# A change to a kernel

A Trainium2 kernel in raw Bass. Each change is traced through the code before it is run; then its result is given, and at the end why.

## The inputs

From the reference program:

~~~python
kernel_name = 'mk_decoder_preln_d4_seqx_r8_3357f6'
~~~

The reference program's inputs, by name, type and shape:

~~~text
x: float32 [8, 128, 128]
ctx_1024: float32 [8, 128, 128]
mask_BxSxS2_bf0: bool [8, 128, 128]
L0_attn_Wq: float32 [128, 1024]
L0_attn_Wkv: float32 [128, 64]
L0_attn_null_kv: float32 [64]
L0_attn_Wout: float32 [1024, 128]
L0_xattn_Wk: float32 [128, 128]
L0_xattn_bk: float32 [128]
L0_xattn_Wq: float32 [128, 128]
L0_xattn_bq: float32 [128]
L0_xattn_Wv: float32 [128, 128]
L0_xattn_bv: float32 [128]
L0_xattn_W1: float32 [128, 512]
L0_xattn_b1: float32 [512]
L0_xattn_W2: float32 [512, 128]
L0_xattn_b2: float32 [128]
L0_ffn_w_gate: float32 [512, 128]
L0_ffn_w_up: float32 [512, 128]
L0_ffn_w_down: float32 [128, 512]
L1_attn_in_proj_w: float32 [644, 128]
L1_attn_conv_w: float32 [384, 4]
L1_attn_conv_b: float32 [384]
L1_attn_init_states: float32 [4, 64, 64]
L1_attn_dt_bias: float32 [4]
L1_attn_A_log: float32 [4]
L1_attn_D: float32 [4]
L1_attn_norm_w: float32 [256]
L1_attn_out_proj_w: float32 [128, 256]
L1_xattn_wq_w: float32 [128, 128]
L1_xattn_wq_b: float32 [128]
L1_xattn_wk_w: float32 [128, 128]
L1_xattn_wk_b: float32 [128]
L1_xattn_wv_w: float32 [128, 128]
L1_xattn_wv_b: float32 [128]
L1_xattn_wo_w: float32 [128, 128]
L1_xattn_wo_b: float32 [128]
L1_ffn_router_scale: float32 [128]
L1_ffn_router_w: float32 [128, 8]
L1_ffn_gating_w: float32 [8, 2, 256, 128]
L1_ffn_linear_w: float32 [8, 256, 128]
L1_ffn_per_expert_scale: float32 [8]
L2_attn_Wq: float32 [128, 768]
L2_attn_Wk: float32 [128, 768]
L2_attn_Wv: float32 [128, 1536]
L2_attn_Wg: float32 [128, 1536]
L2_attn_Wo: float32 [1536, 128]
L2_attn_conv_q: float32 [768, 4]
L2_attn_conv_k: float32 [768, 4]
L2_attn_conv_v: float32 [1536, 4]
L2_attn_Wgk: float32 [128, 12]
L2_attn_Wb: float32 [128, 12]
L2_attn_b_b: float32 [12]
L2_attn_A_log: float32 [12]
L2_attn_dt_bias: float32 [12]
L2_attn_g_norm_weight: float32 [128]
L2_xattn_w_q: float32 [128, 128]
L2_xattn_b_q: float32 [128]
L2_xattn_w_k: float32 [128, 128]
L2_xattn_b_k: float32 [128]
L2_xattn_w_v: float32 [128, 128]
L2_xattn_b_v: float32 [128]
L2_xattn_w_o: float32 [128, 128]
L2_xattn_b_o: float32 [128]
L2_ffn_router_w: float32 [64, 128]
L2_ffn_correction_bias: float32 [64]
L2_ffn_up_w: float32 [64, 128, 64]
L2_ffn_down_w: float32 [64, 64, 128]
L2_ffn_shared_up_w: float32 [128, 256]
L2_ffn_shared_down_w: float32 [256, 128]
L3_attn_w_r: float32 [128, 128]
L3_attn_w_k: float32 [128, 128]
L3_attn_w_v: float32 [128, 128]
L3_attn_w_g: float32 [128, 128]
L3_attn_w_o: float32 [128, 128]
L3_attn_time_maa_k: float32 [128]
L3_attn_time_maa_v: float32 [128]
L3_attn_time_maa_r: float32 [128]
L3_attn_time_maa_g: float32 [128]
L3_attn_time_decay: float32 [16]
L3_attn_time_faaaa: float32 [16]
L3_attn_ln_g: float32 [128]
L3_attn_ln_b: float32 [128]
L3_xattn_Wq: float32 [128, 128]
L3_xattn_Wk: float32 [128, 128]
L3_xattn_Wv: float32 [128, 128]
L3_xattn_Wo: float32 [128, 128]
L3_ffn_W1: float32 [8, 128, 512]
L3_ffn_b1: float32 [8, 512]
L3_ffn_W2: float32 [8, 512, 128]
L3_ffn_b2: float32 [8, 128]
L3_ffn_Wr: float32 [128, 8]
L3_ffn_br: float32 [8]
~~~

## The kernel

This version passes the check below. Parts that the changes do not touch are left out, as marked.

~~~python
import numpy as np
import concourse.bass as bass
from concourse import mybir
F32 = mybir.dt.float32
BF16 = mybir.dt.bfloat16
U8 = mybir.dt.uint8
ALU = mybir.AluOpType
ACT = mybir.ActivationFunctionType
X = mybir.AxisListType.X
B, T, D = 8, 128, 128
H, HD = 16, 8
TOK = B * T
HALF = 512
# ... lines 14 to 21 left out
def pipeline(engine, step, per, lag, units=None):
# ... lines 23 to 55 left out
def bc(ap, axis, n):
    a = ap.unsqueeze(axis)
    shape = list(a.shape)
    shape[axis] = n
    return a.to_broadcast(shape)
def rows_of(ap, n):
    return ap.rearrange("p (a b) -> p a b", a=n)
def layer_norm(nc, g, st, loads, awaited):
    norm = Norm(nc, g, st, name="first_")
    with nc.Block() as block:
# ... lines 66 to 83 left out
        def _(act):
            for half in range(2):
                norm.keep(act, half, g.bank[half])
# ... lines 87 to 91 left out
def turn_context(nc, g, loads):
    with Stage(nc, "context") as st:
        ctx = st.sb("ctx", [T, B, D])
        loaded, turned = st.sem("loaded"), st.sem("turned")
        with nc.Block() as block:
# ... lines 97 to 113 left out
            def _(act):
                for half in range(2):
                    act.wait_ge(turned, half + 1)
                    nc.scalar.activation(g.ctxT[:, half * HALF:(half + 1) * HALF], g.bank[half][:], ACT.Copy)
            @block.vector
            def _(dve):
# ... lines 120 to 124 left out
                nc.vector.tensor_reduce(g.in_group[:], g.const["head"].rearrange("p (i r) -> p r i", r=4), X, ALU.add)
# ... lines 126 to 132 left out
class Norm:
    def __init__(self, nc, g, st, ahead=False, name="norm_"):
        self.nc, self.g = nc, g
        name = "ahead_" if ahead else name
        (self.var_ready, self.rstd_ready, self.h_ready, self.turned, self.hT_kept) = (
            st.sem(name + s) for s in ("var_ready", "rstd_ready", "h_ready", "turned", "hT_kept"))
        self.stats, self.moments, self.var, self.rstd, self.power = g.norm_scratch
        self.rooted, self.scaled, self.kept = 0, 0, 0
        if not ahead:
# ... lines 142 to 147 stand in the diff
            return
        for n in range(4 * half, 4 * half + 4):
            nc.vector.bn_stats(self.stats[:, n, :], g.x[:, n, :])
        dve.drain()
        for n in range(4 * half, 4 * half + 4):
            nc.vector.bn_aggr(self.moments[:, n, :], self.stats[:, n, :])
        dve.drain()
        b = slice(4 * half, 4 * half + 4)
        nc.vector.tensor_scalar(self.var[:, b], self.moments[:, b, 1], eps, None, ALU.add).then_inc(self.var_ready, 1)
    def invert(self, pool, half):
        if half < self.rooted:
            return
        b = slice(4 * half, 4 * half + 4)
        pool.wait_ge(self.var_ready, half + 1 - self.rooted)
        self.nc.gpsimd.tensor_tensor(self.rstd[:, b], self.var[:, b], self.power[:, b], ALU.pow).then_inc(self.rstd_ready, 1)
    def scale(self, dve, half):
        nc, g = self.nc, self.g
        if half < self.scaled:
            return
        if half >= self.rooted:
            dve.wait_ge(self.rstd_ready, half + 1 - self.rooted)
        for n in range(4 * half, 4 * half + 4):
            nc.vector.tensor_scalar(g.h[:, n, :], g.x[:, n, :], self.moments[:, n, 0:1], self.rstd[:, n:n + 1],
                                    ALU.subtract, ALU.mult).then_inc(self.h_ready, 1)
    def turn(self, pe, half, bank):
        if half < self.kept:
            return
        for j in range(4):
            if half >= self.scaled:
                pe.wait_ge(self.h_ready, 4 * (half - self.scaled) + j + 1)
            last = self.nc.tensor.transpose(bank[:, j * T:(j + 1) * T], self.g.h[:, 4 * half + j, :], self.g.ident)
        last.then_inc(self.turned, 1)
    def await_turned(self, engine, half):
        if half >= self.kept:
            engine.wait_ge(self.turned, half + 1 - self.kept)
    def keep(self, act, half, bank):
        if half < self.kept:
            return
        self.await_turned(act, half)
        self.nc.scalar.activation(self.g.hT[:, half * HALF:(half + 1) * HALF], bank[:], ACT.Copy).then_inc(self.hT_kept, 1)
    def await_kept(self, engine, half):
        if half >= self.kept:
            engine.wait_ge(self.hT_kept, half + 1 - self.kept)
def multi_query_attention(nc, g, w, st):
    NH, DH, Q = 16, 64, 4
    UNITS = B * NH // Q
    SCALE = DH ** -0.5
    W = T + 2
    norm, ahead = Norm(nc, g, st), Norm(nc, g, st, ahead=True)
    qT, kvT, kv = st.sb("qT", [128, NH // 2, TOK]), st.sb("kvT", [128, B, W]), st.sb("kv", [T, B, DH])
    causal, null_wide = st.sb("causal", [T, W], BF16), st.sb("null_wide", [128, T])
    top, shift, sums, inv = (st.sb(s, [T, 4, Q]) for s in ("top", "shift", "sums", "inv"))
    p, pT, oT = st.sb("p", [T, 4, Q, W]), st.sb("pT", [T, 3, Q * T]), st.sb("oT", [128, 4, 2 * T])
    (made, kept_act, kept_dve, null_ready, null_done, scored, shifted, exped, inverted, normed, turned, pT_kept_act,
     pT_kept_dve, mixed, oT_kept, projected, added) = (
        st.sem(s) for s in ("made", "kept_act", "kept_dve", "null_ready", "null_done", "scored", "shifted", "exped",
                            "inverted", "normed", "turned", "pT_kept_act", "pT_kept_dve", "mixed", "oT_kept",
                            "projected", "added"))
    bank = g.bank
# ... lines 207 to 223 left out
        j, half = (Q0.index(i), 0) if i in Q0 else (Q1.index(i), 1)
# ... lines 225 to 230 left out
    with nc.Block() as block:
# ... lines 232 to 235 left out
        def _(pool):
# ... lines 237 to 245 left out
            for m in range(UNITS):
                pool.wait_ge(inverted, m + 1)
                nc.gpsimd.tensor_tensor(p[:, m % 4, :, 0:T], p[:, m % 4, :, 0:T], bc(inv[:, m % 4, :], 2, T),
                                        ALU.mult).then_inc(normed, 1)
# ... lines 250 to 252 left out
        def _(pe):
            def make(i, lhsT, half):
                if i >= 4:
                    await_kept(pe, i - 4)
                nc.tensor.matmul(part(i)[:], lhsT, g.hT[:, half * HALF:(half + 1) * HALF], start=True, stop=True).then_inc(made, 1)
            def make_queries(i):
                j, half = (Q0.index(i), 0) if i in Q0 else (Q1.index(i), 1)
                make(i, w["wq"][:, j * 128:(j + 1) * 128], half)
            def make_values(i, half):
                await_kept(pe, i - 4)
                for j in range(4):
                    b = 4 * half + j
                    last = nc.tensor.matmul(part(i)[:, j * DH:(j + 1) * DH], g.hT[:, b * T:(b + 1) * T],
                                            w["wkv2"][:, 0:DH], start=True, stop=True)
                last.then_inc(made, 1)
            def scores(s):
# ... lines 269 to 279 left out
                if s >= 3:
                    pe.wait_ge(exped, s - 2)
# ... lines 282 to 290 left out
                last.then_inc(scored, 1)
            def turn(m):
                pe.wait_ge(normed, m + 1)
                if m >= 1:
                    await_pT(pe, m - 1)
                for i in range(Q):
                    last = nc.tensor.transpose(tps[:, i * T:(i + 1) * T], p[:, m % 4, i, 0:T], g.ident)
                last.then_inc(turned, 1)
            def mix(m):
                await_pT(pe, m)
                if m >= 1:
                    pe.wait_ge(oT_kept, m)
                if m >= 3:
                    pe.wait_ge(added, (m - 1) // 2)
# ... lines 305 to 308 left out
            def project(h):
                pe.wait_ge(oT_kept, min(2 * h + 3, UNITS))
                if h >= 1:
                    pe.wait_ge(added, h)
                for m in (2 * h, 2 * h + 1):
                    for j in range(2):
                        pair = 2 * (m % 4) + j
                        last = nc.tensor.matmul(out_bank, oT[:, m % 4, j * T:(j + 1) * T],
                                                w["wout"][:, pair * D:(pair + 1) * D],
                                                start=(m % 2 == 0 and j == 0), stop=(m % 2 == 1 and j == 1))
                last.then_inc(projected, 1)
# ... lines 320 to 344 left out
            for s in range(2, UNITS + 6):
# ... lines 346 to 353 left out
                if s == 32:
                    pe.wait_ge(exped, 30)
                    ahead.turn(pe, 0, bank[4])
        @block.scalar
        def _(act):
            def keep_hT(half):
                act.wait_ge(norm.turned, half + 1)
                nc.scalar.activation(g.hT[:, half * HALF:(half + 1) * HALF], part(3 * half)[:], ACT.Copy).then_inc(kept_act, 1)
            def keep_queries(i):
                act.wait_ge(made, MADE.index(i) + 1)
                nc.scalar.activation(queries(i), part(i)[:], ACT.Copy).then_inc(kept_act, 1)
            def weigh(s):
# ... lines 366 to 369 left out
                for a in range(2):
                    for j in range(2):
                        i = 2 * a + j
                        last = nc.scalar.activation(p[:, s % 4, i, 0:T + 1], bank[k + a][:, j * W:j * W + T + 1], ACT.Exp,
                                                    bias=shift[:, s % 4, i:i + 1], scale=SCALE,
                                                    accum_out=sums[:, s % 4, i:i + 1])
                last.then_inc(exped, 1)
# ... lines 377 to 401 left out
        def _(dve):
            def keep_keys(i, half):
                dve.wait_ge(made, MADE.index(i) + 1)
                nc.vector.tensor_copy(keys(half), rows_of(part(i)[:], 4)).then_inc(kept_dve, 1)
            def keep_queries(i):
                dve.wait_ge(made, MADE.index(i) + 1)
                nc.vector.tensor_copy(queries(i), part(i)[:]).then_inc(kept_dve, 1)
            def keep_values(i, half):
                dve.wait_ge(made, MADE.index(i) + 1)
                nc.vector.tensor_tensor(kv[:, 4 * half:4 * half + 4, :], rows_of(part(i)[:, 0:4 * DH], 4),
                                        bc(w["null_row"][:, 0:DH], 1, 4), ALU.subtract).then_inc(kept_dve, 1)
            def find_shift(s):
                dve.wait_ge(scored, s + 1)
                nc.vector.tensor_reduce(top[:, s % 4, :].rearrange("p (a j) -> p a j", a=2), both_banks(s), X, ALU.max)
                dve.drain()
                nc.vector.tensor_scalar(shift[:, s % 4, :], top[:, s % 4, :], -SCALE, None, ALU.mult).then_inc(shifted, 1)
            def invert(m):
                dve.wait_ge(exped, m + 1)
                nc.vector.reciprocal(inv[:, m % 4, :], sums[:, m % 4, :]).then_inc(inverted, 1)
# ... lines 421 to 425 left out
            def keep_mixed(m):
# ... lines 427 to 429 left out
                nc.vector.tensor_copy(oT[:, m % 4, :], oT_bank).then_inc(oT_kept, 1)
            def add(h):
                dve.wait_ge(projected, h + 1)
                nc.vector.tensor_tensor(g.x[:, h // 2, :], g.x[:, h // 2, :], out_bank, ALU.add).then_inc(added, 1)
            norm.take_moments(dve, 0)
            norm.take_moments(dve, 1)
            norm.scale(dve, 0)
            norm.scale(dve, 1)
            keep_keys(KV0, 0)
# ... lines 439 to 441 left out
            keep_queries(Q0[1])
            keep_queries(Q0[3])
            keep_values(VAL0, 0)
            find_shift(0)
            keep_queries(Q0[5])
            keep_queries(Q0[7])
            find_shift(1)
            invert(0)
            keep_keys(KV1, 1)
            keep_queries(Q1[1])
            keep_queries(Q1[3])
            invert(1)
            keep_queries(Q1[5])
            keep_queries(Q1[7])
            keep_values(VAL1, 1)
            for s in range(2, UNITS + 6):
# ... lines 458 to 463 left out
                if 2 <= s - 1 < UNITS:
                    invert(s - 1)
                if 0 <= s - 4 < UNITS:
                    keep_mixed(s - 4)
                if s == 24:
                    dve.drain()
                    ahead.take_moments(dve, 0)
                if s == 29:
                    dve.wait_ge(norm.turned, 2)
# ... lines 473 to 480 stand in the diff
    ks, values = st.sb("ks", [128, 4, TOK]), st.sb("values", [T, B, H, 4 * HD])
    shift, kT, minus = st.sb("shift", [128, 4]), st.sb("kT", [128, HALF]), st.sb("minus", [128, 4, T])
    slots = values[:].rearrange("p b (j s) (t d) -> p (b j) (s t) d", s=2, d=HD)[:, :, 0::5, :]
    counters = values[:].rearrange("p b (j s) d -> p (b j) (s d)", s=2)[:, :, 2 * HD::4 * HD + 1]
    qT, oT = st.sb("qT", [128, TOK]), st.sb("oT", [128, TOK])
# ... lines 486 to 503 stand in the diff
        return t[:, half * HALF:(half + 1) * HALF]
    with nc.Block() as block:
        @block.sync
        def _(sp):
            start_loads(sp, st.loads, [])
        @block.gpsimd
        def _(pool):
            if mask_source is not None:
                pool.wait_ge(g.mask_loaded, 16)
# ... lines 513 to 526 stand in the diff
            nc.gpsimd.memset(counters[:, 32:64, :], 1.0).then_inc(cleared, 1)
            pool.wait_ge(kT_kept, 1)
            nc.gpsimd.tensor_tensor(ks[:, :, HALF:TOK], bc(kT[:], 1, 4), bc(g.in_group[:], 2, HALF),
                                    ALU.mult).then_inc(k_kept_too, 1)
            if last_bias:
                pool.wait_ge(norm.h_ready, 4 * (2 - norm.scaled))
                nc.gpsimd.tensor_tensor(g.x[:], g.x[:], bc(w["bo"], 1, B), ALU.add).then_inc(biased, 1)
            if carries:
# ... lines 535 to 542 stand in the diff
                    b = 4 * half + j
                    last = nc.tensor.matmul(v_bank[half][:, j * D:(j + 1) * D], g.ctxT[:, b * T:(b + 1) * T], w["wv"],
                                            start=False, stop=True, skip_group_check=True)
# ... lines 546 to 557 stand in the diff
                if n >= 1:
                    pe.wait_ge(topT_kept, n)
                if n >= 3:
                    pe.wait_ge(raw_kept, n - 2)
                if n >= 4:
                    pe.wait_ge(oT_kept, n - 3)
                if mask is not None:
                    if n == 0 and mask_source is not None:
                        pe.wait_ge(mask_ready, 1)
                    for i in range(G):
                        nc.tensor.matmul(score[i][:], g.ident_bf[:], bc(mask(n), 1, 4), start=True, stop=False)
                for i in range(G):
                    rows = slice(32 * i, 32 * i + 32)
                    nc.tensor.matmul(score[i][:], qT[rows, n * T:(n + 1) * T], ks[rows, :, n * T:(n + 1) * T],
                                     start=mask is None, stop=True).then_inc(scored, 1)
            def flip_scores(n):
# ... lines 574 to 586 stand in the diff
                                         skip_group_check=True)
                for r in range(4):
                    for i in range(G):
                        rows = slice(32 * i, 32 * i + 32)
                        nc.tensor.matmul(flip[i][:, r * T:(r + 1) * T], ks[rows, r, n * T:(n + 1) * T],
                                         qT[rows, n * T:(n + 1) * T], start=(mask is None and r == 0), stop=False,
                                         skip_group_check=True)
                for r in range(4):
                    for i in range(G):
                        rows = slice(32 * i, 32 * i + 32)
                        last = nc.tensor.matmul(flip[i][:, r * T:(r + 1) * T], minus[rows, r, :], topT[rows, :],
# ... lines 598 to 600 left out
            def mix_values(n):
                pe.wait_ge(exped, G * (n + 1))
# ... lines 603 to 607 left out
                            h = 8 * R + 2 * j + s
                            last = nc.tensor.matmul(mix[32 * j:32 * j + 32, R * T:(R + 1) * T], values[:, n, h, :],
                                                    pT[:, n % 2, h, :], start=(s == 0), stop=(s == 1))
                last.then_inc(mixed, 1)
            def turn_out(n):
                pe.wait_ge(normed, n + 1)
                if n + 3 < B:
                    pe.wait_ge(topped, G * (n + 3) + 2)
                nc.tensor.transpose(o_bank, o[:].rearrange("p m s d -> p (m s d)"), g.ident).then_inc(o_turned, 1)
            def turn_top(n):
                pe.wait_ge(topped, G * (n + 1))
# ... lines 619 to 626 stand in the diff
                if n + 1 < B:
                    pe.wait_ge(exped, G * (n + 1) + 1)
                for R in range(2):
                    last = nc.tensor.transpose(turned_bank[:, R * T:(R + 1) * T], raw[:, R, :], g.ident)
                last.then_inc(turned, 1)
# ... lines 632 to 653 stand in the diff
                    scores(k)
                if 0 <= k - 1 < B:
# ... lines 656 to 679 stand in the diff
            def keep_values(half):
                act.wait_ge(cleared, half + 1)
                act.wait_ge(v_made, half + 1)
                nc.scalar.activation(slots[:, 32 * half:32 * half + 32], v_bank[half][:].rearrange("p (m s d) -> p m s d", s=2, d=HD),
                                     ACT.Copy).then_inc(v_kept, 1)
            def weigh(n, banks):
                if n >= 2:
                    act.wait_ge(mixed, n - 1)
                for i in banks:
                    act.wait_ge(flipped, G * n + i + 1)
                    nc.scalar.activation(pT[:, n % 2, 4 * i:4 * i + 4, :], rows_of(flip[i][:], 4), ACT.Exp,
                                         scale=scale).then_inc(exped, 1)
            def keep_out(n):
                act.wait_ge(o_turned, n + 1)
                nc.scalar.activation(oT[:, n * T:(n + 1) * T], o_bank, ACT.Copy).then_inc(oT_kept, 1)
            def keep_raw(n):
                act.wait_ge(mixed, n + 1)
# ... lines 697 to 728 stand in the diff
                for i in range(G):
                    dve.wait_ge(scored, G * n + i + 1)
                    nc.vector.tensor_reduce(top[:, 32 * i:32 * i + 32:HD], rows_of(score[i][:], 4), X,
                                            ALU.max).then_inc(topped, 1)
            def keep_top(n):
                dve.wait_ge(top_turned, n + 1)
                nc.vector.tensor_copy(topT[:], top_bank).then_inc(topT_kept, 1)
            def normalise(n):
# ... lines 737 to 740 left out
                nc.vector.tensor_tensor(o[:], heads[:, :, 0:2 * HD].rearrange("p m (s d) -> p m s d", s=2),
                                        bc(inv[:], 3, HD), ALU.mult).then_inc(normed, 1)
            def add(n):
                if n == 0 and last_bias:
# ... lines 745 to 769 stand in the diff
def cross_attention(nc, g, w, st):
    small_head_attention(nc, g, w, st, HD ** -0.5, g.ctxT, out_weight=w["wo"])
def masked_cross_attention(nc, g, w, st):
    mask = st.sb("mask", [T, B, T], BF16)
    small_head_attention(nc, g, w, st, HD ** -0.5, g.ctxT, lambda n: mask[:, n, :], (mask, g.mask8), out_weight=w["wo"])
def attention_with_mlp(nc, g, w, st):
    NJ = 4
    bank = g.bank
    oT, hid = small_head_attention(nc, g, w, st, 1.0, g.hT, lambda n: g.shifted_bf[:, 0, :])
    up, kept, down = st.sem("up"), st.sem("kept"), st.sem("down")
    ahead = Norm(nc, g, st, ahead=True)
    ternary = TernaryWeights(nc, g, st)
    with nc.Block() as block:
        @block.gpsimd
        def _(pool):
            ahead.invert(pool, 0)
        @block.tensor
        def _(pe):
            for m in range(2 * NJ):
                j, half = m % NJ, m // NJ
                if m >= 6:
                    pe.wait_ge(kept, m - 5)
                if m == 5:
                    ternary.average(pe, bank[7])
                nc.tensor.matmul(bank[m % 6][:], w["w1"][:, j * 128:(j + 1) * 128],
                                 oT[:, half * HALF:(half + 1) * HALF], start=True, stop=True).then_inc(up, 1)
            for b in range(B):
                if b % 4 == 0:
                    pe.wait_ge(kept, NJ * (b // 4 + 1))
# ... lines 799 to 807 left out
        def _(act):
            for m in range(2 * NJ):
                j, half = m % NJ, m // NJ
                act.wait_ge(up, m + 1)
                nc.scalar.activation(hid[:, j, half * HALF:(half + 1) * HALF], bank[m % 6][:], ACT.Gelu,
                                     bias=w["b1"][:, j:j + 1]).then_inc(kept, 1)
        @block.vector
        def _(dve):
            def add(half):
                b = slice(4 * half, 4 * half + 4)
                dve.wait_ge(down, half + 1)
                nc.vector.tensor_tensor(g.x[:, b, :], g.x[:, b, :], rows_of(bank[6 + half][:], 4), ALU.add)
# ... lines 820 to 825 left out
            ahead.take_moments(dve, 0)
            add(1)
    g.norm_rooted = 1
class TernaryWeights:
# ... lines 830 to 834 left out
    def sum_rows(self, dve):
# ... lines 836 to 840 left out
        nc.vector.tensor_scalar(rowsum[:], rowsum[:], 1.0 / (HALF * D), None, ALU.mult).then_inc(self.summed, 1)
# ... lines 842 to 857 left out
class SoftmaxRouter:
    E = 8
    def __init__(self, nc, g, w, st):
        self.nc, self.g, self.w = nc, g, w
        E = self.E
        self.combine = st.sb("combine", [T, B, E])
        self.logit, self.best, self.keep = st.sb("logit", [T, B, E]), st.sb("best", [T, B, 8]), st.sb("keep", [T, B, E])
        self.total, self.combT = st.sb("total", [T, B]), st.sb("combT", [E, TOK])
        self.made, self.centered, self.exped, self.routed, self.combine_turned, self.combT_kept, self.biases = (
            st.sem(s) for s in ("made", "centered", "exped", "routed", "combine_turned", "combT_kept", "biases"))
# ... lines 868 to 889 left out
    def scalar(self, act):
        act.wait_ge(self.centered, 1)
        self.nc.scalar.activation(self.logit[:], self.logit[:], ACT.Exp).then_inc(self.exped, 1)
    def keep_weights(self, act):
        act.wait_ge(self.combine_turned, 1)
        for half in range(2):
# ... lines 896 to 898 left out
    def vector(self, dve):
        nc, g, w, E = self.nc, self.g, self.w, self.E
        logit, best, keep, total = self.logit, self.best, self.keep, self.total
# ... lines 902 to 911 left out
        dve.wait_ge(self.exped, 1)
# ... lines 913 to 918 left out
        nc.vector.tensor_tensor(self.combine[:], keep[:], bc(total[:], 2, E), ALU.mult).then_inc(self.routed, 1)
    def add_biases(self, dve):
        dve.wait_ge(self.biases, 1)
        for half in range(2):
            b = slice(4 * half, 4 * half + 4)
            self.nc.vector.tensor_tensor(self.g.x[:, b, :], self.g.x[:, b, :], rows_of(self.g.bank[6 + half][:], 4), ALU.add)
class RenormedRouter:
    E = 8
    def __init__(self, nc, g, w, st):
        self.nc, self.g, self.w = nc, g, w
        E = self.E
# ... lines 930 to 932 left out
        self.logit, self.best, self.keep = st.sb("logit", [T, B, E]), st.sb("best", [T, B, 8]), st.sb("keep", [T, B, E])
        self.total, self.fix = st.sb("total", [T, B]), st.sb("fix", [T, B])
        self.power_set, self.squared, self.rms_ready, self.router_ready, self.made, self.centered, self.exped = (
            st.sem(s) for s in ("power_set", "squared", "rms_ready", "router_ready", "made", "centered", "exped"))
# ... lines 937 to 949 left out
    def scalar(self, act):
        act.wait_ge(self.centered, 1)
        self.nc.scalar.activation(self.logit[:], self.logit[:], ACT.Exp).then_inc(self.exped, 1)
# ... lines 953 to 963 left out
    def vector(self, dve):
        nc, g, w, E = self.nc, self.g, self.w, self.E
        logit, best, keep, total, fix = self.logit, self.best, self.keep, self.total, self.fix
# ... lines 967 to 977 left out
        dve.wait_ge(self.exped, 1)
# ... lines 979 to 991 left out
class GroupedRouter:
    E, G, SCALE = 64, 8, 2.5
    def __init__(self, nc, g, w, st):
        self.nc, self.g, self.w = nc, g, w
        E, G = self.E, self.G
        self.combine = st.sb("combine", [T, B, E])
        self.score, self.biased, self.chosen, self.rest = (st.sb(s, [T, B, E]) for s in ("score", "biased", "chosen", "rest"))
# ... lines 999 to 1019 left out
    def score_groups(self, dve, half):
        nc, G = self.nc, self.G
        score, biased, chosen, rest = (self.of(t, half) for t in (self.score, self.biased, self.chosen, self.rest))
# ... lines 1023 to 1038 left out
        nc, G = self.nc, self.G
# ... lines 1040 to 1055 left out
    def choose_experts(self, dve, half):
        nc = self.nc
        biased, rest, best = (self.of(t, half) for t in (self.biased, self.rest, self.best))
# ... lines 1059 to 1064 left out
    def weigh_experts(self, dve, half):
        nc = self.nc
        score, chosen, rest, combine = (self.of(t, half) for t in (self.score, self.chosen, self.rest, self.combine))
# ... lines 1068 to 1081 left out
def many_experts(nc, g, w, st):
    SHARED, TILES, AHEAD, BATCH, RING = 2, 32, 20, 4, 3
    PER_HALF = SHARED + TILES
    UNITS = 2 * PER_HALF
    norm, route = Norm(nc, g, st), GroupedRouter(nc, g, w, st)
    bank = g.bank
# ... lines 1088 to 1098 left out
        half, j = k // PER_HALF, k % PER_HALF
        return half, j < SHARED, (TILES + j if j < SHARED else j - SHARED)
    def weighed_before(k):
        half, j = k // PER_HALF, k % PER_HALF
# ... lines 1103 to 1250 left out
def gated_experts(nc, g, w, st):
    E, TILES = 8, 2
    norm, route = Norm(nc, g, st), RenormedRouter(nc, g, w, st)
    bank = g.bank
    act_out, aT = st.sb("act_out", [128, 2, TILES, HALF]), st.sb("aT", [128, 2, TILES, HALF])
    hidden, activated, gated, summed, added = (st.sem(s) for s in ("hidden", "activated", "gated", "summed", "added"))
# ... lines 1257 to 1260 left out
    with nc.Block() as block:
# ... lines 1262 to 1270 left out
        def _(pe):
# ... lines 1272 to 1280 left out
            def project_down(m):
                half, ex, u = unit(m)
                pe.wait_ge(gated, TILES * (m + 1))
                if m >= 2:
                    pe.wait_ge(added, m - 1)
# ... lines 1286 to 1348 left out
def wide_experts(nc, g, w, st):
    E, TILES = 8, 4
    norm, route = Norm(nc, g, st), SoftmaxRouter(nc, g, w, st)
    bank = g.bank
    rows, shift = st.sb("rows", [E * TILES, 128]), st.sb("shift", [128, E * TILES])
    aT = st.sb("aT", [128, 2, TILES, HALF])
    rows_loaded, rows_turned, shift_kept, hidden, activated, summed, added = (
# ... lines 1356 to 1361 left out
    with nc.Block() as block:
# ... lines 1363 to 1409 left out
        def _(act):
# ... lines 1411 to 1415 left out
            for m in range(UNITS):
# ... lines 1417 to 1421 left out
                for j in range(TILES):
                    act.wait_ge(hidden, TILES * m + j + 1)
                    nc.scalar.activation(aT[:, u, j, :], up[j][:], ACT.Gelu,
                                         bias=shift[:, TILES * ex + j:TILES * ex + j + 1]).then_inc(activated, 1)
# ... lines 1426 to 1449 left out
def ternary_ffn(nc, g, w, st):
    INNER, PAIRS = HALF, B // 2
    bank, wq, unit = g.bank, g.ternary_wq, g.ternary_unit
    norm, ahead = Norm(nc, g, st), Norm(nc, g, st, ahead=True)
# ... lines 1454 to 1460 left out
    quantised, h_turned, hqT_kept, hidden, silu_ready, prod_ready, inverted, scaled, rounded, prod_turned, prodT_kept, made, added = (
# ... lines 1462 to 1464 left out
    with nc.Block() as block:
# ... lines 1466 to 1474 left out
        def _(pe):
# ... lines 1476 to 1501 left out
            def project(q):
                for u in range(2):
                    pe.wait_ge(prodT_kept, 2 * q + u + 1)
                    if q >= 1:
                        pe.wait_ge(added, 2 * q + u - 1)
                    for j in range(4):
                        last = nc.tensor.matmul(out[u][:, 0:D], prodT[:, u, j, :], wq[:, 2, j * D:(j + 1) * D],
                                                start=(j == 0), stop=(j == 3))
                    last.then_inc(made, 1)
# ... lines 1511 to 1531 left out
            def scale(q):
                act.wait_ge(inverted, q + 1)
                if q >= 1:
                    act.wait_ge(rounded, q)
                for u in range(2):
                    n = 2 * q + u
                    last = nc.scalar.activation(prodf[:, u, :], prod[:, q % 2, u, :], ACT.Copy, scale=inv2[:, n:n + 1])
                last.then_inc(scaled, 1)
# ... lines 1540 to 1593 left out
            def add(q):
                for n in (2 * q, 2 * q + 1):
                    dve.wait_ge(made, n + 1)
                    nc.vector.scalar_tensor_tensor(g.x[:, n, :], out[n % 2][:, 0:D], out_scale[:, n:n + 1], g.x[:, n, :],
                                                   ALU.mult, ALU.add).then_inc(added, 1)
# ... lines 1599 to 1620 left out
def time_mix(nc, g, w, st):
    bank = g.bank
    QUARTERS, PAIR, GROUP = B // 2, 2 * T, 4
    norm, ahead = Norm(nc, g, st), Norm(nc, g, st, ahead=True)
    hTp = st.sb("hTp", [D, B, T + 1])
    one_minus = st.sb("one_minus", [D, 4])
    own, earlier = st.sb("own", [D, 4, D]), st.sb("earlier", [D, 4, D])
    kT, gateT = st.sb("kT", [D, TOK]), st.sb("gateT", [D, TOK])
# ... lines 1629 to 1643 left out
     var_ready, rstd_ready, rstd_turned, rstdT_kept, spread, scaled, gated, made, added) = (st.sem(x) for x in names)
    R, K, V, G = range(4)
    turn_bank, r_bank, k_bank, v_bank, g_bank = bank[0:2], (bank[2], bank[7]), (bank[3], bank[6]), (bank[4], bank[7]), bank[6:8]
    score, y_bank, c_bank, small_bank, last_bank = bank[0:4], bank[4], bank[5], bank[6], (bank[7], *bank[0:3])
# ... lines 1648 to 1653 left out
    with nc.Block() as block:
# ... lines 1655 to 1687 left out
        def _(pe):
# ... lines 1689 to 1754 left out
            def project(q):
                pe.wait_ge(gated, q + 1)
                for i in range(2):
                    last = nc.tensor.matmul(last_bank[q][:, PAIR + i * D:PAIR + (i + 1) * D], z[:, q % 2, i * T:(i + 1) * T], w["w_o"],
                                            start=True, stop=True)
                last.then_inc(made, 1)
# ... lines 1761 to 1813 left out
        def _(act):
# ... lines 1815 to 1829 left out
            def keep_values(half):
                act.wait_ge(cleared, half + 1)
                act.wait_ge(v_made, half + 1)
                nc.scalar.activation(slots[:, 4 * half:4 * half + 4].rearrange("p b j s d -> p (b j) s d"),
                                     v_bank[half][:].rearrange("p (m s d) -> p m s d", s=4, d=HD), ACT.Copy).then_inc(v_kept, 1)
# ... lines 1835 to 1927 left out
            def scale(q):
                dve.wait_ge(spread, q + 1)
                if q >= 2:
                    dve.wait_ge(made, q - 1)
                nc.vector.scalar_tensor_tensor(z[:, q % 2, :], last_bank[q][:, 0:PAIR], ln_cols[:, 0:1], cT[:, q % 2, :],
                                               ALU.mult, ALU.mult).then_inc(scaled, 1)
                dve.drain()
                dve.wait_ge(g_kept, q // 2 + 1)
                nc.vector.scalar_tensor_tensor(z[:, q % 2, :], z[:, q % 2, :], ln_cols[:, 1:2], gateT[:, q * PAIR:(q + 1) * PAIR],
                                               ALU.add, ALU.mult).then_inc(gated, 1)
            def add(q):
                dve.wait_ge(made, q + 1)
                b = slice(2 * q, 2 * q + 2)
                nc.vector.tensor_tensor(g.x[:, b, :], g.x[:, b, :], rows_of(last_bank[q][:, PAIR:2 * PAIR], 2),
                                        ALU.add).then_inc(added, 1)
# ... lines 1943 to 1976 left out
    g.norm_scaled, g.norm_kept = 1, 0
# ... lines 1978 to 1989 left out
def state_space(nc, g, w, st):
    norm = Norm(nc, g, st)
    NH, DH, DS, TAPS = 4, 64, 64, 4
    DI = NH * DH
    bank = g.bank
# ... lines 1995 to 2102 left out
    staged, exponents, prods, decay_ready, pairs, summed, y_made, rms_ready, y_ready, y_turned, yT_kept, made, added = (
# ... lines 2104 to 2229 left out
def delta_rule(nc, g, w, st):
    norm, ahead = Norm(nc, g, st), Norm(nc, g, st, ahead=True)
    NH, DK, DV, TAPS, G, NB = 12, 64, 128, 4, 4, 32
    GROUPS = NH // G
    ORDER = (2, 3, 0, 1, 4, 5, 6, 7)
    FIRST = (2, 3, 4, 0, 1, 5, 6, 7)
    bank, banks = g.bank, g.banks
    TILES = [M for M in range(8 * GROUPS) if M < 8 or M % 8 < 4]
# ... lines 2238 to 2282 left out
     var_ready, rstd_ready, gated, o_turned, yT_kept, out_made, added) = (st.sem(x) for x in names)
# ... lines 2284 to 2330 left out
    with nc.Block() as block:
# ... lines 2332 to 2387 left out
                last = nc.gpsimd.tensor_copy(pick[:, i, 2 * i:2 * i + 2], g.const["half"])
# ... lines 2389 to 2416 left out
        def _(pe):
            def project(M):
                hg, m = M // 8, M % 8
                if M == 0:
                    norm.await_kept(pe, 0)
                if hg == 0:
                    if m >= 3:
                        tile_read(pe, M - 3)
                elif m < 2:
                    pe.wait_ge(p_ready, B * hg)
                else:
                    tile_read(pe, M - 2)
                for half in range(2):
                    if M == 0 and half == 1:
                        norm.await_kept(pe, 1)
                    last = nc.tensor.matmul(bank[pair_at(M) + half], weights_of(M)[0], g.hT[:, half * HALF:(half + 1) * HALF],
                                            start=True, stop=True)
                last.then_inc(proj, 1)
# ... lines 2435 to 3067 left out
    g.norm_scaled, g.norm_kept = 1, 1
# ... lines 3069 to 3079 left out
    g.banks = nc.alloc_psum_tensor("banks", [128, 8, HALF], F32)
    g.bank = [g.banks[:, n, :] for n in range(8)]
# ... lines 3082 to 3087 left out
    g.in_group, g.ones_slots = sb("in_group", [128, 4], F32), sb("ones_slots", [T, 4, 32], F32)
# ... lines 3089 to 3094 left out
    g.norm_rooted, g.norm_scaled, g.norm_kept = 0, 0, 0
# ... lines 3096 to 3106 left out
        elif name in ("L2_attn", "L3_ffn"):
            tile = g.region_b[:, 0:cols]
        elif name in first_b:
            at = sum(layouts[n][1] for n in first_b[:first_b.index(name)])
            tile = g.region_b[:, at:at + cols]
        elif name in last_c:
            at = sum(layouts[n][1] for n in last_c[:last_c.index(name)])
            tile = g.region_c[:, at:at + cols]
        elif name in first_c:
# ... lines 3116 to 3187 left out
def attention_pieces(weights, biases=None):
# ... lines 3189 to 3192 left out
    bq, bk, bv, bo = biases
    return pieces + [("bq", column(bq)), ("bk", column(bk)), ("bv", every_row(bv)), ("bo", every_row(bo))]
def state_space_pieces(i):
    w_in, conv_w, conv_b = i["L1_attn_in_proj_w"], i["L1_attn_conv_w"], i["L1_attn_conv_b"]
    parts = ((0, 128), (128, 256), (256, 320), (320, 384))
    taps, shift = np.zeros((128, 4, 4), np.float32), np.zeros((128, 4), np.float32)
# ... lines 3199 to 3272 left out
~~~

## The check

Each version is built for the chip and then run in the instruction-level simulator with its race detector on. The run must end, and the outputs must be finite and agree with the reference within bounds. A version can fail by a data race, a semaphore race, a deadlock, NaN or inf, wrong values, a read of memory that it has not written, or a refusal by the build. The simulator fills memory that was never written with NaN and refuses most reads of bytes that still belong to an earlier tile.

## Change 1, to the kernel above

~~~diff
--- before.py
+++ after.py
@@ -142,6 +142,9 @@
             self.scaled, self.kept = g.norm_scaled, g.norm_kept
             self.rooted = max(g.norm_rooted, self.scaled)
             g.norm_rooted, g.norm_scaled, g.norm_kept = 0, 0, 0
+    @staticmethod
+    def is_kept(g):
+        return g.norm_kept == 1
     def take_moments(self, dve, half, eps=1e-5):
         nc, g = self.nc, self.g
         if half < self.rooted:
@@ -473,8 +476,10 @@
                     ahead.scale(dve, 0)
     g.norm_scaled, g.norm_kept = 1, 1
 def small_head_attention(nc, g, w, st, scale, keys_from, mask=None, mask_source=None, out_weight=None):
-    LAST = B + 3
+    LAST = B + 4
     G = 4
+    split = Norm.is_kept(g)
+    FIRST = HALF // 2 if split else HALF
     carries = out_weight is not None
     norm = Norm(nc, g, st)
     ahead = Norm(nc, g, st, ahead=True) if carries else None
@@ -486,18 +491,19 @@
     top, topT = st.sb("top", [T, 128]), st.sb("topT", [128, T])
     pT, raw = st.sb("pT", [T, 2, H, T]), st.sb("raw", [128, 2, T])
     inv, o = st.sb("inv", [T, H // 2, 2]), st.sb("o", [T, H // 2, 2, HD])
-    (cleared, shift_ready, minus_ready, mask_ready, q_made, q_kept, k_made, k_kept, k_kept_too,
+    (cleared, shift_ready, minus_ready, mask_ready, q_made, q_kept, k_made, k_made_too, k_kept, k_kept_by_dve, k_kept_too,
      kT_kept, v_made, v_kept, biased, scored, topped, top_turned, topT_kept, flipped, exped, mixed, raw_kept, turned,
      normed, o_turned, oT_kept, projected, added) = (
         st.sem(s) for s in ("cleared", "shift_ready", "minus_ready", "mask_ready", "q_made",
-                            "q_kept", "k_made", "k_kept", "k_kept_too", "kT_kept", "v_made", "v_kept", "biased", "scored",
+                            "q_kept", "k_made", "k_made_too", "k_kept", "k_kept_by_dve", "k_kept_too", "kT_kept", "v_made", "v_kept", "biased", "scored",
                             "topped", "top_turned", "topT_kept", "flipped", "exped", "mixed", "raw_kept", "turned",
                             "normed", "o_turned", "oT_kept", "projected", "added"))
     bank = g.bank
     score, flip = bank[0:4], bank[4:8]
+    k_bank_too = bank[3]
     mix, o_bank, top_bank = bank[0], bank[1][:, 0:T], bank[3][:, 0:T]
     turned_bank, out_bank = bank[4], bank[5][:, 0:D]
-    hT_bank, q_bank, k_bank, v_bank = (bank[0], bank[4]), (bank[2], bank[5]), (bank[1], bank[6]), (bank[3], bank[7])
+    hT_bank, q_bank, k_bank, v_bank = (bank[0], bank[4]), (bank[2], bank[7]), (bank[1], bank[6]), (bank[7], bank[5])
     keys_here = keys_from is g.hT
     last_bias = "bo" in w.places and out_weight is not None
     def half_of(t, half):
@@ -513,14 +519,14 @@
                 nc.gpsimd.tensor_scalar(mask_source[0][:], mask_source[1][:], NEG, None, ALU.mult).then_inc(mask_ready, 1)
             pool.wait_ge(w.loaded, 16)
             nc.gpsimd.tensor_tensor(shift[:], g.in_group[:], w["bk"].to_broadcast([128, 4]), ALU.mult).then_inc(shift_ready, 1)
+            norm.invert(pool, 0)
+            nc.gpsimd.memset(top[:], 0.0)
+            nc.gpsimd.tensor_scalar(minus[:], bc(g.in_group[:], 2, T), -1.0, None, ALU.mult).then_inc(minus_ready, 1)
+            norm.invert(pool, 1)
             for b in range(4):
                 nc.gpsimd.memset(values[:, b, :, :], 0.0)
-            nc.gpsimd.memset(top[:], 0.0)
-            nc.gpsimd.tensor_scalar(minus[:], bc(g.in_group[:], 2, T), -1.0, None, ALU.mult).then_inc(minus_ready, 1)
             pool.drain()
             nc.gpsimd.memset(counters[:, 0:32, :], 1.0).then_inc(cleared, 1)
-            norm.invert(pool, 0)
-            norm.invert(pool, 1)
             for b in range(4, B):
                 nc.gpsimd.memset(values[:, b, :, :], 0.0)
             pool.drain()
@@ -535,8 +541,13 @@
                 ahead.invert(pool, 0)
         @block.tensor
         def _(pe):
-            def make_keys(half):
-                nc.tensor.matmul(k_bank[half][:], w["wk"], half_of(keys_from, half), start=True, stop=True).then_inc(k_made, 1)
+            def make_first_keys():
+                nc.tensor.matmul(k_bank[0][:, 0:FIRST], w["wk"], keys_from[:, 0:FIRST], start=True, stop=True).then_inc(k_made, 1)
+                if split:
+                    nc.tensor.matmul(k_bank_too[:, 0:HALF - FIRST], w["wk"], keys_from[:, FIRST:HALF],
+                                     start=True, stop=True).then_inc(k_made_too, 1)
+            def make_more_keys():
+                nc.tensor.matmul(k_bank[1][:], w["wk"], half_of(keys_from, 1), start=True, stop=True).then_inc(k_made, 1)
             def make_values(half):
                 nc.tensor.matmul(v_bank[half][:], g.ident, bc(w["bv"], 1, 4), start=True, stop=False, skip_group_check=True)
                 for j in range(4):
@@ -546,12 +557,15 @@
                 last.then_inc(v_made, 1)
             def make_queries(half):
                 norm.await_kept(pe, half)
+                if half == 1:
+                    pe.wait_ge(v_kept, 1)
                 nc.tensor.matmul(q_bank[half][:], w["wq"], half_of(g.hT, half), start=True, stop=True).then_inc(q_made, 1)
             def scores(n):
                 if n == 0:
                     pe.wait_ge(q_kept, 1)
                     pe.wait_ge(k_kept, 4)
-                    pe.wait_ge(v_kept, 1)
+                if n == 0 and split:
+                    pe.wait_ge(k_kept_by_dve, 4)
                 if n == 4:
                     pe.wait_ge(q_kept, 2)
                     pe.wait_ge(k_kept_too, 1)
@@ -574,13 +588,15 @@
                 pe.wait_ge(topT_kept, n + 1)
                 if n == 0:
                     pe.wait_ge(v_kept, 2)
+                    pe.wait_ge(kT_kept, 1)
+                    pe.wait_ge(q_kept, 2)
                     pe.wait_ge(minus_ready, 1)
                 if n >= 1:
                     pe.wait_ge(exped, G * n)
                 if n >= 2:
                     pe.wait_ge(normed, n - 1)
-                if n >= 3 and out_weight is not None:
-                    pe.wait_ge(added, n - 2)
+                if n >= 4 and out_weight is not None:
+                    pe.wait_ge(added, n - 3)
                 if mask is not None:
                     for i in range(G):
                         nc.tensor.matmul(flip[i][:], mask(n), bc(g.ident_bf[:], 1, 4), start=True, stop=False,
@@ -619,8 +635,8 @@
                 nc.tensor.transpose(top_bank, top[:], g.ident).then_inc(top_turned, 1)
             def project(n):
                 pe.wait_ge(oT_kept, n + 1)
-                if n + 2 < B:
-                    pe.wait_ge(exped, G * (n + 2) + 2)
+                if n + 3 < B:
+                    pe.wait_ge(exped, G * (n + 3) + 2)
                 nc.tensor.matmul(out_bank, oT[:, n * T:(n + 1) * T], out_weight, start=True, stop=True).then_inc(projected, 1)
             def turn_mixed(n):
                 pe.wait_ge(raw_kept, n + 1)
@@ -632,22 +648,25 @@
             pe.wait_ge(w.loaded, 16)
             if norm.kept:
                 make_queries(0)
+                make_first_keys()
+            elif keys_here:
+                norm.turn(pe, 0, hT_bank[0])
+                make_queries(0)
+                make_first_keys()
+            else:
+                make_first_keys()
+            make_values(0)
             if not keys_here:
-                make_keys(0)
-            if norm.scaled and not norm.kept:
+                make_more_keys()
+            make_values(1)
+            if not norm.kept and not keys_here:
                 norm.turn(pe, 0, hT_bank[0])
-            make_values(0)
-            if not norm.scaled:
-                norm.turn(pe, 0, hT_bank[0])
-            if not norm.kept:
                 make_queries(0)
-            if keys_here:
-                make_keys(0)
             scores(0)
             norm.turn(pe, 1, hT_bank[1])
             make_queries(1)
-            make_keys(1)
-            make_values(1)
+            if keys_here:
+                make_more_keys()
             turn_top(0)
             for k in range(1, LAST):
                 if k < B:
@@ -656,24 +675,27 @@
                     flip_scores(k - 1)
                 if 0 <= k - 2 < B:
                     mix_values(k - 2)
+                if k < B:
+                    turn_top(k)
                 if 0 <= k - 3 < B:
                     turn_out(k - 3)
-                if k < B:
-                    turn_top(k)
-                if 0 <= k - 3 < B and out_weight is not None:
-                    project(k - 3)
+                if carries and k == B + 2:
+                    ahead.turn(pe, 0, score[2])
+                if 0 <= k - 4 < B and out_weight is not None:
+                    project(k - 4)
                 if 0 <= k - 2 < B:
                     turn_mixed(k - 2)
-                if carries and k == B:
-                    ahead.turn(pe, 0, score[2])
         @block.scalar
         def _(act):
             def keep_keys():
                 act.wait_ge(shift_ready, 1)
                 act.wait_ge(k_made, 1)
                 for r in range(4):
-                    nc.scalar.activation(ks[:, r, 0:HALF], k_bank[0][:], ACT.Identity, bias=shift[:, r:r + 1],
+                    nc.scalar.activation(ks[:, r, 0:FIRST], k_bank[0][:, 0:FIRST], ACT.Identity, bias=shift[:, r:r + 1],
                                          scale=g.in_group[:, r:r + 1]).then_inc(k_kept, 1)
+            def keep_more_keys():
+                act.wait_ge(k_made, 2)
+                nc.scalar.activation(kT[:], k_bank[1][:], ACT.Identity, bias=w["bk"]).then_inc(kT_kept, 1)
             def keep_queries(half):
                 act.wait_ge(q_made, half + 1)
                 nc.scalar.activation(half_of(qT, half), q_bank[half][:], ACT.Identity, bias=w["bq"]).then_inc(q_kept, 1)
@@ -697,32 +719,40 @@
                 nc.scalar.activation(raw[:], rows_of(mix[:, 0:2 * T], 2), ACT.Copy).then_inc(raw_kept, 1)
             if norm.kept:
                 keep_queries(0)
+            elif keys_here:
+                norm.keep(act, 0, hT_bank[0])
+                keep_queries(0)
+            keep_keys()
+            if not norm.kept and not keys_here:
+                norm.keep(act, 0, hT_bank[0])
+                keep_queries(0)
+            keep_values(0)
             if not keys_here:
-                keep_keys()
-            norm.keep(act, 0, hT_bank[0])
-            if not norm.kept:
-                keep_queries(0)
-            if keys_here:
-                keep_keys()
-            keep_values(0)
+                keep_more_keys()
+            keep_values(1)
             norm.keep(act, 1, hT_bank[1])
             keep_queries(1)
-            act.wait_ge(k_made, 2)
-            nc.scalar.activation(kT[:], k_bank[1][:], ACT.Identity, bias=w["bk"]).then_inc(kT_kept, 1)
-            keep_values(1)
+            if keys_here:
+                keep_more_keys()
             for k in range(1, LAST):
                 if 0 <= k - 1 < B:
                     weigh(k - 1, (0, 1))
+                if 0 <= k - 2 < B:
+                    keep_raw(k - 2)
                 if 0 <= k - 3 < B:
                     keep_out(k - 3)
-                if 0 <= k - 2 < B:
-                    keep_raw(k - 2)
                 if 0 <= k - 1 < B:
                     weigh(k - 1, (2, 3))
-                if carries and k == B:
+                if carries and k == B + 2:
                     ahead.keep(act, 0, score[2])
         @block.vector
         def _(dve):
+            def keep_keys():
+                dve.wait_ge(shift_ready, 1)
+                dve.wait_ge(k_made_too, 1)
+                for r in range(4):
+                    nc.vector.tensor_scalar(ks[:, r, FIRST:HALF], k_bank_too[:, 0:HALF - FIRST], g.in_group[:, r:r + 1], shift[:, r:r + 1],
+                                            ALU.mult, ALU.add).then_inc(k_kept_by_dve, 1)
             def find_top(n):
                 if n >= 1:
                     dve.wait_ge(top_turned, n)
@@ -745,25 +775,27 @@
                     dve.wait_ge(biased, 1)
                 dve.wait_ge(projected, n + 1)
                 nc.vector.tensor_tensor(g.x[:, n, :], g.x[:, n, :], out_bank, ALU.add).then_inc(added, 1)
+            if split:
+                keep_keys()
             norm.take_moments(dve, 0)
             norm.take_moments(dve, 1)
             norm.scale(dve, 0)
             norm.scale(dve, 1)
             dve.wait_ge(minus_ready, 1)
             for k in range(LAST):
+                if carries and k == 8:
+                    dve.drain()
+                    ahead.take_moments(dve, 0)
+                if carries and k == 9:
+                    norm.await_turned(dve, 1)
+                    ahead.scale(dve, 0)
                 if k < B:
                     find_top(k)
                     keep_top(k)
-                if 0 <= k - 3 < B and out_weight is not None:
-                    add(k - 3)
+                if 0 <= k - 4 < B and out_weight is not None:
+                    add(k - 4)
                 if 0 <= k - 2 < B:
                     normalise(k - 2)
-                if carries and k == 7:
-                    dve.drain()
-                    ahead.take_moments(dve, 0)
-                if carries and k == 8:
-                    norm.await_turned(dve, 1)
-                    ahead.scale(dve, 0)
     if carries:
         g.norm_scaled, g.norm_kept = 1, 1
     return oT, ks
~~~

### Trace

Step 1. Hunks in order.
- `Norm.is_kept`: a pure test of `g.norm_kept`.
- `LAST` goes from B+3=11 to B+4=12. `split` and `FIRST` (256 or 512) are new.
- New semaphores `k_made_too`, `k_kept_by_dve`.
- Banks: `k_bank_too`=3, `q_bank`=(2,7), `v_bank`=(7,5); `k_bank`=(1,6) and `hT_bank`=(0,4) stay.
- Pool: `top`, `minus` and the inverts move ahead of the `values` memsets.
- PE: first keys may be split; `make_queries(1)` waits `v_kept` 1; `scores(0)` and `flip_scores(0)` waits change; the `added` wait becomes n-3 from n>=4.
- `project(n)` waits `exped` 4(n+3)+2 if n+3<8.
- PE setup is reordered. In the loop, `turn_top` precedes `turn_out`, `project(k-4)` replaces `project(k-3)`, and `ahead.turn` moves to k=10.
- Activation setup is reordered; `keep_raw` comes before `keep_out`; `ahead.keep` is at k=10.
- DVE: new `keep_keys`; `add(k-4)` replaces `add(k-3)`; ahead moments at k=8, scale at k=9.

Step 2. `is_kept(g)` is read before `Norm(nc, g, st)` zeroes `g.norm_kept`, so `split` sees the old value. When split, columns 0:256 of `ks` come from Activation and 256:512 from DVE. Both multiply by `in_group` and add `shift`, so the values match. The DVE operands are a PSUM input, [128,1] scalars and an SBUF output, all legal. `scores(0)` waits `k_kept` 4 and `k_kept_by_dve` 4, which covers both writers of `ks`.

Step 3. Setup banks. Does `scores(0)` overwrite an unread bank among 0..3? Bank 0 (hT) is read by `norm.keep` before `keep_queries(0)` on Activation, covered by `q_kept` 1. Bank 1 is covered by `k_kept` 4, bank 2 by `q_kept` 1, bank 3 by `k_kept_by_dve` 4. `make_queries(1)` writes bank 7 after `v_kept` 1, the read of `v_bank[0]`. `flip_scores(0)` waits `v_kept` 2 (bank 5), `kT_kept` 1 (bank 6) and `q_kept` 2 (bank 7, and bank 4 through the earlier `norm.keep(act, 1, ...)`). All eight are covered.

Step 4. Can the setup deadlock? DVE `keep_keys` needs `shift_ready`, raised by Pool before any invert, and `k_made_too`, which PE raises early after `make_queries(0)`. Pool's inverts then wait `var_ready` from DVE, which needs nothing further from Pool. `keep_values(0)` waits `cleared` after both inverts; PE reaches `make_values(0)` without waiting for it. In the cross-attention order with the norm not kept, PE makes the values before turning hT, and Activation keeps first keys, hT, queries and then values. No cycle appears.

Step 5. Loop, middle trip k=5. PE runs scores(5), flip_scores(4), mix_values(3), turn_top(5), turn_out(2), project(1), turn_mixed(3). `flip_scores(4)` waits `added` 1, the read of bank 5 by `add(0)`; project(0) ran at k=4. `project(1)` waits `exped` 4*4+2=18, so flip[1] of n=4 has been read. `turn_mixed(3)` waits `exped` 17, so flip[0] has been read. Activation: `keep_raw(3)` waits mixed 4, and mix_values(3) needs `exped` 16 from the trip before, so moving it ahead of weigh (2,3) makes no cycle on the printed lines. `turn_out(2)` waits topped 22 and `scores(6)` waits `oT_kept` 3. The lines inside `mix_values` and `normalise` left out are not needed here.

Step 6. The ahead norm. `ahead.take_moments(dve, 0)` at k=8 reads x tiles 0..3; add(3) ran at k=7 and a drain follows. `ahead.scale` at k=9 follows, awaiting the main norm's turn. `ahead.turn` at k=10 writes bank 2; the last `find_top(7)` is long done through topped 32. This is ordered.

Step 7. Single output bank: `out_bank` is bank 5 for every n. What keeps `project(n)` from overwriting it before `add(n-1)` has read it? `project` itself waits only for `oT_kept` n+1 and, for n+3<8, `exped` 4(n+3)+2. The rest comes from neighbours on PE.
- n=4, k=8: `flip_scores(7)` waited `added` 4, so add(3) is done.
- n=5, k=9: no flip_scores. `turn_out(6)` precedes and waits normed 7. DVE at k=8 runs add(4), then normalise(6), so add(4) is covered.
- n=6, k=10: `turn_out(7)` waits normed 8. DVE at k=9 runs add(5), then normalise(7). Covered.
- n=7, k=11: only `project(7)` is left on PE, since k-3=8 and k-2=9 are out of range.

Step 8. Follow n=7. `add(6)` is on DVE at k=10 and waits projected 7. `project(7)` waits `oT_kept` 8, raised by `keep_out(7)` at Activation k=10. That waits `o_turned` 8, from `turn_out(7)`, which waits normed 8 from DVE k=9. No event in that chain waits for add(6). Could `ahead.turn` at PE k=10 help? It waits h_ready from `ahead.scale` at DVE k=9, again earlier than add(6), and it stands before project(6). `exped` is skipped as 10 is not below 8, and `added` is waited only in `flip_scores`, last run at k=8. So nothing orders DVE's read of bank 5 in add(6) with PE's write of the same bytes in project(7).

Step 9. Was this covered before? With `LAST`=11, project(7) ran at k=10 behind turn_out(7), whose normed 8 followed add(6) at DVE k=9. The lag from 3 to 4 removed that cover for the last tile. The Trainium skill's PSUM page says that a PE write beside a VectorE read in one bank and quadrant raises a collision, and asks for a semaphore guard by bank. The engines are unsynchronised, so PE's program order gives none here.

Step 10. Does it execute? `carries` is true for both cross-attention variants, which pass `out_weight`. In those stages project(6) and project(7) are adjacent on PE, and `oT_kept` 8 may already have arrived while add(6) is only starting. The access pair is unordered whatever the timing.

Step 11. Weighing: setup, key split and middle trips close on printed waits, and no deadlock or illegal operand was found. Wrong values could follow if project(7) lands first, but the race detector meets the unordered bank 5 accesses before any output comparison. The forecast is a data race between `project(7)` and `add(6)`.

Verdict before the run: it fails with a data race (chance of passing: 5 in 100).

### Result

The version failed with a data race.

~~~text
PsumBankConflict: PSUM bank conflict (core 0): PE WRITE(banks) and the earlier Activation READ(banks) both use PSUM bank 1, partitions 0-31, and nothing orders them: the earlier instruction is Activation instruction #214 and engine PE is only synchronized with Activation instructions through #213.
Prior Instruction I-2478 : ACT Activation wait:S[L0_xattn_o_turned]>=7 out=[dt.float32@L0_xattn_oT_set+768:[[1024, 128], [1, 128]]] in=[dt.float32@banks_set+512:[[4096, 128], [1, 128]], 0, 1, 0] func=ActivationFunctionType.Copy  update:S[L0_xattn_oT_kept]++1
Current Instruction I-2350 :  PE Matmult wait:S[L0_xattn_normed]>=8 out=[dt.float32@banks_set+512:[[4096, 128], [1, 128]]] in=[dt.float32@w_const_set:[[530, 128], [1, 128]], dt.float32@L0_xattn_o_set:[[128, 128], [1, 128]]] start_tensor_calc=True stop_tensor_calc=True is_transpose=True tile_size=(128, 128) tile_position=(0, 0)  update:S[L0_xattn_o_turned]++1
~~~

## Trying a fix

The earlier access is Activation #214: its wait `o_turned` 7 marks `keep_out(6)`, reading bank 1. The current PE write waits `normed` 8: `turn_out(7)`. PE knows Activation through #213, `keep_raw(7)`, from `raw_kept` 8 in `turn_mixed(7)`; the swap put `keep_raw` before `keep_out`. In the stages that pass `out_weight`, which L0_xattn does not, `project(6)` formerly waited `oT_kept` 7 at k=9, before `turn_out(7)` at k=10; `project(k - 4)` now follows it. Earlier tiles are covered: n=1 to 4 by `scores(n + 3)`, n=5 by `exped` 28 in `flip_scores(7)`, n=6 most likely by `exped` 32 in `mix_values(7)`. `turn_out` must wait `oT_kept` n, a direct guard that keeps the new order. The lag also leaves bank 5 open between `add(6)` and `project(7)`, as step 8 found; `project` needs `added` n.

~~~diff
--- before.py
+++ after.py
@@ -630,4 +630,6 @@
                 if n + 3 < B:
                     pe.wait_ge(topped, G * (n + 3) + 2)
+                if n >= 1:
+                    pe.wait_ge(oT_kept, n)
                 nc.tensor.transpose(o_bank, o[:].rearrange("p m s d -> p (m s d)"), g.ident).then_inc(o_turned, 1)
             def turn_top(n):
@@ -638,4 +640,6 @@
                 if n + 3 < B:
                     pe.wait_ge(exped, G * (n + 3) + 2)
+                if n >= 1:
+                    pe.wait_ge(added, n)
                 nc.tensor.matmul(out_bank, oT[:, n * T:(n + 1) * T], out_weight, start=True, stop=True).then_inc(projected, 1)
             def turn_mixed(n):
~~~

`oT_kept` n counts `keep_out(n - 1)`, and `added` n counts `add(n - 1)`, so both single banks are read before PE writes them again. Each awaited event belongs to the trip before the waiting PE trip and needs only earlier PE work, so no cycle is expected. No buffer or semaphore is added. The remaining risk is another ordering lost through the longer lag in left-out lines, such as those of `mix_values` or `normalise`; a pass is likely. Chance of passing: 86 in 100.

The patched version passed the check.

The run confirms that the patched version passes the check; it was not run on a chip. The patch cures the fault and keeps the new order. By the code both waits add order only at n=7, since other waits already imply them at smaller n. The `added` wait was not run alone, so its need rests on the code.

## Why change 1 failed

The deciding rule comes from the message and the Trainium skill's PSUM page: a PE write beside a ScalarE read of one bank and quadrant is a collision, raised as an error with wrong data. Before the change `raw_kept` in `turn_mixed(7)` covered the last tile in L0_xattn, since `keep_out(6)` then stood before `keep_raw(7)`; in the stages that pass `out_weight` the wait in `project(6)` covered it too. A chip would be exposed too, when the two overlap or when the write comes first, since both use the same 128 columns; not run.

The trace in hindsight. The class was reached by another pair. Steps 7 to 9 found `project(7)` against `add(6)` in bank 5. By the code that pair is unordered too, but only in the stages that pass `out_weight`, which L0_xattn does not, and the failing run does not show it; the patched version orders it with `added` 7.

Step 11 is false where it names `project(7)` and `add(6)` as the pair reported. Step 5 is false where it says that `keep_raw` moves ahead of weigh (2,3): it stood there before, and the change moves it ahead of `keep_out`. That step looked only at k=5, and never asked who guards bank 1 in the last trips. Deciding steps 7 and 8 hold for bank 5.

To carry over. When a pipeline stage that waits on a semaphore is moved a trip later, or two evacuations on one engine are swapped, check for every single PSUM bank which wait still orders the next write after the last read, especially in the final trips, where the waits of `scores`, `flip_scores` and `mix_values` have ended.
